# A change to a kernel

A Trainium2 kernel in raw Bass. Each change is traced through the code before it is run; then its result is given, and at the end why.

## The inputs

From the reference program:

~~~python
kernel_name = 'mk_gnn_ffn_d4_gnn_r32_7aec33'
~~~

The reference program's inputs, by name, type and shape:

~~~text
x: float32 [3125, 256]
src: int32 [53125]
dst: int32 [53125]
edge_attr_3: float32 [53125, 3]
edge_weight: float32 [53125]
L0_gnn_W_neigh: float32 [256, 256]
L0_gnn_W_self: float32 [256, 256]
L0_gnn_b_self: float32 [256]
L0_ffn_attention_mask: float32 [8, 1, 1, 128]
L0_ffn_wr: float32 [256, 1]
L0_ffn_br: float32 [1]
L0_ffn_w1: float32 [256, 1024]
L0_ffn_b1: float32 [1024]
L0_ffn_w2: float32 [1024, 256]
L0_ffn_b2: float32 [256]
L1_gnn_W: float32 [256, 256]
L1_gnn_a_src: float32 [8, 32]
L1_gnn_a_dst: float32 [8, 32]
L1_gnn_edge_W: float32 [256, 3]
L1_gnn_edge_b: float32 [256]
L1_gnn_bias: float32 [256]
L1_ffn_gate_w: float32 [256, 8]
L1_ffn_gate_b: float32 [8]
L1_ffn_w1: float32 [8, 256, 1024]
L1_ffn_b1: float32 [8, 1024]
L1_ffn_w2: float32 [8, 1024, 256]
L1_ffn_b2: float32 [8, 256]
L2_gnn_weight_l: float32 [256, 256]
L2_gnn_bias_l: float32 [256]
L2_gnn_weight_r: float32 [256, 256]
L2_gnn_bias_r: float32 [256]
L2_ffn_gamma: float32 [256]
L2_ffn_beta: float32 [256]
L2_ffn_Wr: float32 [256, 8]
L2_ffn_br: float32 [8]
L2_ffn_W1: float32 [8, 256, 512]
L2_ffn_b1: float32 [8, 512]
L2_ffn_W2: float32 [8, 512, 256]
L2_ffn_b2: float32 [8, 256]
L3_gnn_W1: float32 [256, 128]
L3_gnn_b1: float32 [128]
L3_gnn_W2: float32 [128, 256]
L3_gnn_b2: float32 [256]
L3_ffn_W1: float32 [256, 1024]
L3_ffn_b1: float32 [1024]
L3_ffn_Wg: float32 [1024, 8]
L3_ffn_bg: float32 [8]
L3_ffn_Wd: float32 [8, 1024, 256]
L3_ffn_bd: float32 [8, 256]
~~~

## The kernel

This version passes the check below. Parts that the changes do not touch are left out, as marked.

~~~python
import concourse.bass as bass
from concourse import mybir
from concourse.bass import ds
from contextlib import ExitStack
F32, I32, U32 = mybir.dt.float32, mybir.dt.int32, mybir.dt.uint32
ALU, ACT, AX = mybir.AluOpType, mybir.ActivationFunctionType, mybir.AxisListType
P = 128
NODES, D = 3125, 256
EDGES = 53125
NT = 26
ROWS = NT * P
FULL = NODES // P
REST = NODES - FULL * P
ET = 416
# ... lines 15 to 20 left out
LANES = 4
BF16 = mybir.dt.bfloat16
ST = 25
# ... lines 24 to 32 stand in the diff
    def sb(name, shape, dt=F32):
        return stack.enter_context(nc.sbuf_tensor(g.tag + name, shape, dt))
    g.x = sb("x_nodes", [P, NT, D])
    g.xn = sb("xn_nodes", [P, NT, D])
# ... lines 37 to 43 left out
    g.base = sb("pair_base", [1, ET // 2], I32)
    g.ident = sb("identity", [P, P])
    g.iota = sb("iota_row", [P, 2 * P])
    g.ones = sb("ones", [P, P])
    g.node_id = sb("node_id", [P, NT])
    g.eps = sb("eps", [P, 1])
# ... lines 50 to 61 stand in the diff
    with ExitStack() as stack:
        sem = lambda n: nc.alloc_semaphore(g.tag + n)
        x_cleared, idx_loaded = sem("x_cleared"), sem("idx_loaded")
# ... lines 65 to 67 left out
        win_sum, step = sem("win_sum"), sem("window_step")
        wi = stack.enter_context(nc.sbuf_tensor(g.tag + "window_tile", [1, ET], I32))
        df = stack.enter_context(nc.sbuf_tensor(g.tag + "dst_f", [P, ET], F32))
        first = stack.enter_context(nc.sbuf_tensor(g.tag + "pair_first", [1, ET // 2, 2], F32))
# ... lines 72 to 82 left out
        def _(pool):
            nc.gpsimd.memset(g.ident[:, :], 0.0).then_inc(ident0, 1)
            nc.gpsimd.iota(g.iota[:, :], [[1, 2 * P]], base=0, channel_multiplier=0,
                           allow_small_or_imprecise_dtypes=True).then_inc(consts, 1)
            nc.gpsimd.iota(g.node_id[:, :], [[P, NT]], base=0, channel_multiplier=1,
                           allow_small_or_imprecise_dtypes=True).then_inc(consts, 1)
            pool.wait_ge(ident0, 1)
            nc.gpsimd.affine_select(out=g.ident[:, :], in_=g.ident[:, :], compare_op=ALU.not_equal, fill=1.0,
                                    base=0, pattern=[[-1, P]], channel_multiplier=1).then_inc(consts, 1)
        @block.vector
        def _(dve):
# ... lines 94 to 101 left out
            nc.vector.tensor_scalar(g.base[:, :].unsqueeze(2), of_pair(g.dstc[0:1, :]), ROWS - 2 * P, None, ALU.min).then_inc(step, 1)
            dve.wait_ge(win, 1)
            nc.vector.tensor_scalar(first[:, :, :], of_pair(df[0:1, :]).to_broadcast([1, ET // 2, 2]), float(ROWS - 2 * P), None, ALU.min).then_inc(win, 1)
# ... lines 105 to 107 left out
            nc.vector.tensor_tensor(g.local[:, 0:ET], df[:, :], g.ps[0][:, 0:ET], ALU.subtract).then_inc(step, 1)
            dve.wait_ge(step, 4)
        @block.tensor
        def _(pe):
            pe.wait_ge(win, 2)
            pe.wait_ge(consts, 7)
# ... lines 114 to 131 stand in the diff
        place_weights(nc, g, pool, t, t + 1)
def layer_norm(nc, g, table, meanwhile=None, arrived=None):
    with ExitStack() as stack:
# ... lines 135 to 239 left out
def project(nc, g, name, weights, bias, width, stage, finish, chunks=2, meanwhile=None):
# ... lines 241 to 321 left out
def load_weights(nc, g, name, pairs):
    with ExitStack() as stack:
        loaded = nc.alloc_semaphore(g.tag + name + "_loaded")
# ... lines 325 to 330 left out
def loads(nc, g, name, pairs):
    loaded = nc.alloc_semaphore(g.tag + name + "_loaded")
# ... lines 333 to 343 left out
        for lo, hi, piece in zip(g.x_cuts, g.x_cuts[1:], g.x_in):
# ... lines 345 to 349 left out
        sb = lambda n, s: stack.enter_context(nc.sbuf_tensor(g.tag + n, s, F32))
# ... lines 351 to 355 left out
G0 = 8
NG0 = ET // G0
KEYS = 1
def layer0_sums(nc, g, a, table, w_self, b_self, inv):
    key_bytes = nc.dram_tensor("key_bytes", (3, ET * P), BF16).ap()
    with ExitStack() as stack:
        sem = lambda n: nc.alloc_semaphore(g.tag + "sum_" + n)
        sb = lambda n, s, d=F32: stack.enter_context(nc.sbuf_tensor(g.tag + "sum_" + n, s, d))
        gathered = [sem(f"gathered{u}") for u in range(U)]
        key_in = [sem(f"key_in{k}") for k in range(2)]
        zeroed, weights_in, shared = sem("weights_zeroed"), sem("weights_in"), sem("shared")
        cleared, negated, far, hot, summed, added, rows_in_, row_key, stored, step, numbered, last_seen, lined, spread, ones_cast = (sem(n) for n in (
# ... lines 368 to 380 stand in the diff
        high_i = sb("high_i", [P, ET], I32)
        xnt = g.acc[:, :, :].rearrange("p t d -> p (t d)").rearrange("p (c n) -> p c n", c=2)
        block = stack.enter_context(nc.Block(g.tag + "sum_edges"))
# ... lines 384 to 386 left out
        def _(sp):
            sp.dma_start(ri[:, 0, :], a.src_row.rearrange("(k n) -> k n", n=4 * P)).then_inc(rows_in_, 16)
            sp.dma_start(edge_w[:, :], a.edge_weight_cols).then_inc(weights_in, 16)
            sp.dma_start(ri[:, 1, :], a.dst_row[1:1 + ET * P].rearrange("(k n) -> k n", n=4 * P)).then_inc(rows_in_, 16)
            sp.wait_ge(row_key, 8)
# ... lines 392 to 400 stand in the diff
                    if k >= 2:
                        sp.wait_ge(spread, 2 * KEYS * (k - 1))
                    sp.dma_start(key_line[:, k % 2, :], key_bytes[:, c * G0 * P:(c + KEYS) * G0 * P]).then_inc(key_in[k % 2], 16)
                if c >= 2:
# ... lines 405 to 417 stand in the diff
                nc.gpsimd.indirect_dma_start(rows[:, t % U, :], None, table,
                                             bass.IndirectOffsetOnAxis(ap=g.srcc[:, t:t + 1].bitcast(U32), axis=0)).then_inc(gathered[t % U], 16)
# ... lines 420 to 432 stand in the diff
                k = c // KEYS
                if c == 0 and h == 0:
                    pe.wait_ge(ones_cast, 1)
# ... lines 436 to 442 stand in the diff
                if n >= 1:
                    pe.wait_ge(used, n)
                for c in range(2):
                    last = nc.tensor.transpose(g.ps[5][:, c * P:(c + 1) * P], g.xn[:, n, c * P:(c + 1) * P], g.ident[:, :])
                last.then_inc(turned, 1)
            def own_product(n):
                pe.wait_ge(lifted, n + 1)
# ... lines 450 to 454 left out
            nc.tensor.matmul(g.ps[7][:, 0:ET], pick_last[:, :], dstf[:, :], start=True, stop=True).then_inc(last_seen, 1)
# ... lines 456 to 479 left out
        def _(act):
            def far_from(p):
                if p >= 2:
                    act.wait_ge(hot, p - 1)
                for k in range(2):
                    at = slice(k * P, P + 2 * k * P)
# ... lines 486 to 503 left out
        def _(dve):
            base = [nc.vector.alloc_register(g.tag + f"sum_base{u}") for u in range(REGS)]
            nc.vector.tensor_scalar(minus_local[:, :], g.local[:, 0:ET], -1.0, None, ALU.mult).then_inc(negated, 1)
            nc.vector.memset(addends[:, :, 0:1], 1.0).then_inc(step, 1)
            nc.vector.tensor_copy(pick_last[:, :], g.ident[:, P - 1:P].to_broadcast([P, P])).then_inc(step, 1)
            nc.vector.tensor_copy(srcf[:, :], g.srcc[:, 0:ET]).then_inc(step, 1)
            nc.vector.tensor_copy(dstf[:, :], g.dstc[:, :]).then_inc(step, 1)
            nc.vector.memset(ones3[:, :], 1.0).then_inc(ones_cast, 1)
            dve.wait_ge(rows_in_, 32)
            nc.vector.tensor_scalar(ri[:, 2, :], ri[:, 1, :], 4, None, ALU.logical_shift_right).then_inc(row_key, 1)
            nc.vector.tensor_scalar(ri[:, 3, :], ri[:, 1, :], 15, 4, ALU.bitwise_and, ALU.logical_shift_left).then_inc(row_key, 1)
            nc.vector.tensor_scalar(ri[:, 4, :], ri[:, 0, :], 8, None, ALU.logical_shift_right).then_inc(row_key, 1)
            nc.vector.tensor_scalar(ri[:, 5, :], ri[:, 0, :], 255, None, ALU.bitwise_and).then_inc(row_key, 1)
            dve.wait_ge(row_key, 4)
            nc.vector.tensor_tensor(ri[:, 3, :], ri[:, 3, :], ri[:, 4, :], ALU.add).then_inc(row_key, 1)
            nc.vector.tensor_scalar(byte[:, 0, :], ri[:, 2, :], 65536.0, None, ALU.mult).then_inc(row_key, 1)
            nc.vector.tensor_copy(byte[:, 2, :], ri[:, 5, :]).then_inc(row_key, 1)
            dve.wait_ge(row_key, 7)
            nc.vector.tensor_scalar(byte[:, 1, :], ri[:, 3, :], 256.0, None, ALU.mult).then_inc(row_key, 1)
# ... lines 523 to 534 stand in the diff
            nc.vector.tensor_tensor(own[:, :], own[:, :], low[:, :], ALU.mult).then_inc(step, 1)
            nc.vector.tensor_copy(high[:, :], high_i[:, :]).then_inc(step, 1)
            dve.wait_ge(step, 12)
            nc.vector.tensor_tensor(own[:, :], own[:, :], dstf[:, :], ALU.add).then_inc(step, 1)
            nc.vector.scalar_tensor_tensor(out=low[:, :], in0=high[:, :], scalar=-float(P), in1=dstf[:, :], op0=ALU.mult, op1=ALU.add).then_inc(step, 1)
            dve.wait_ge(step, 14)
            nc.vector.scalar_tensor_tensor(out=low_cell[:, :], in0=srcf[:, :], scalar=float(CELLS), in1=own[:, :], op0=ALU.mult, op1=ALU.add).then_inc(step, 1)
            dve.wait_ge(step, 15)
            nc.vector.scalar_tensor_tensor(out=own[:, :], in0=own[:, :], scalar=float(SRC), in1=srcf[:, :], op0=ALU.mult, op1=ALU.add).then_inc(step, 1)
            dve.wait_ge(step, 16)
            nc.vector.tensor_copy(g.cell[:, :], low_cell[:, :]).then_inc(step, 1)
            nc.vector.tensor_copy(g.share_cell[:, :], own[:, :]).then_inc(step, 1)
            dve.wait_ge(weights_in, 16)
            part = lambda k: addends[:, :, k:k + 1].rearrange("p t o -> p (t o)")
            nc.vector.tensor_copy(part(1), edge_w[:, :]).then_inc(step, 1)
            dve.wait_ge(step, 19)
            nc.vector.tensor_tensor(left[:, :], edge_w[:, :], part(1), ALU.subtract).then_inc(step, 1)
            dve.wait_ge(step, 20)
            nc.vector.tensor_copy(part(2), left[:, :]).then_inc(step, 1)
            dve.wait_ge(step, 21)
            nc.vector.tensor_tensor(part(3), left[:, :], part(2), ALU.subtract).then_inc(step, 1)
            dve.wait_ge(step, 22)
            dve.wait_ge(cleared, 2)
            def match(c, part):
                s, cols = c % 2, lambda v: v[:, c * G0:(c + 1) * G0].unsqueeze(2)
                if part in (0, 2):
                    h = part // 2
# ... lines 562 to 569 stand in the diff
                else:
                    nc.vector.tensor_tensor(high_hot[:, s, :, :], g.iota[:, 0:NT].unsqueeze(1).to_broadcast([P, G0, NT]),
                                            cols(high).to_broadcast([P, G0, NT]), ALU.is_equal).then_inc(matched, 1)
            def share(c):
                dve.wait_ge(counted, c + 1)
                at, cols = 4 * G0 * (c % 2), slice(c * G0, (c + 1) * G0)
                sums = g.ps[4][:, at:at + 4 * G0].rearrange("p (t k) -> p t k", k=4)
                nc.vector.tensor_reduce(g.shares[:, cols], sums[:, :, 1:4], AX.X, ALU.add).then_inc(shared, 1)
                nc.vector.scalar_tensor_tensor(out=g.repeats[:, cols].unsqueeze(2), in0=dstf[:, cols].unsqueeze(2), scalar=float(NODES), in1=sums[:, :, 0:1],
                                               op0=ALU.is_lt, op1=ALU.mult).then_inc(shared, 1)
            for t in range(ET):
                if t % (2 * REGS) == 0:
                    n = min(REGS, (ET - t) // 2)
                    nc.vector.reg_load(base[0:n], g.base[0:1, t // 2:t // 2 + n])
                if t % G0 in (1, 4, 5, 6):
# ... lines 585 to 607 left out
def layer0_neighbours(nc, g, w_neigh, inv):
    with ExitStack() as stack:
        product, added = nc.alloc_semaphore(g.tag + "nb_product"), nc.alloc_semaphore(g.tag + "nb_added")
# ... lines 611 to 692 left out
def layer0_ffn(nc, g, a, table):
    scratch = nc.dram_tensor("score_scratch", (ROWS,), F32).ap()
    with ExitStack() as stack:
        sb = lambda n, s: stack.enter_context(nc.sbuf_tensor(g.tag + n, s, F32))
# ... lines 697 to 699 left out
        weights = [(wr[:, :], across(a.l0f_wr)), (br[:, :], across(a.l0f_br)), (w1[:, :, :], rows_in(a.l0f_w1)),
# ... lines 701 to 703 left out
        with ExitStack() as s2:
# ... lines 705 to 707 left out
            above, ahead, same = (s2.enter_context(nc.sbuf_tensor(g.tag + n, [P, NT], F32)) for n in ("above", "ahead", "same"))
            junk = s2.enter_context(nc.sbuf_tensor(g.tag + "rank_junk", [P, 3, ROWS], F32))
            before = s2.enter_context(nc.sbuf_tensor(g.tag + "before", [P, P], F32))
# ... lines 711 to 848 left out
        sb = lambda n, s, d=F32: stack.enter_context(nc.sbuf_tensor(g.tag + n, s, d))
# ... lines 850 to 854 left out
def gat_features(nc, g, a, htable, kept, alpha, dst_chunks, bias):
    parts = nc.dram_tensor("attr_parts", (3, 3 * ET * P), BF16).ap()
    w_parts = nc.dram_tensor("edge_w_parts", (3, 4, D), BF16).ap()
    with ExitStack() as stack:
        sb = lambda n, s, d=F32: stack.enter_context(nc.sbuf_tensor(g.tag + n, s, d))
# ... lines 860 to 1037 left out
        sb = lambda n, s, d=F32: stack.enter_context(nc.sbuf_tensor(g.tag + "s_" + n, s, d))
# ... lines 1039 to 1157 left out
def edge_softmax(nc, g, alpha, dst):
    BIG = 1e30
    by_chunk = alpha[:, :, :].rearrange("p (c i) h -> p i c h", c=CH)
    with ExitStack() as stack:
        sem = lambda n: nc.alloc_semaphore(g.tag + "m_" + n)
        sb = lambda n, s, d=F32: stack.enter_context(nc.sbuf_tensor(g.tag + n, s, d))
        turned, placed, step, diff, ends, wide, expd, shared, back, home, breaks, barred, scanned, opened = (sem(n) for n in (
            "turned", "placed", "step", "diff", "ends", "wide", "exp", "shared", "back", "home", "breaks", "barred", "scanned", "opened"))
# ... lines 1166 to 1169 left out
        dist, same, before = sb("dist", [P, P], I32), sb("same_head", [P, P], I32), sb("chunk_mask", [P, 2, P])
        cand, cand2, carry, same_f, dist_f = sb("cand", [P, 2, P]), sb("cand2", [P, 2, P]), sb("carry", [P, 2]), sb("same_f", [P, P]), sb("dist_f", [P, P])
        goes_on = sb("goes_on", [P, 2, P])
        blank, zeroed = sem("blank"), [sem(f"counts_zeroed{k}") for k in range(LANES)]
# ... lines 1174 to 1238 left out
        def _(dve):
# ... lines 1240 to 1268 left out
            at = lambda r: g.ps[5][:, r * P:(r + 1) * P]
# ... lines 1270 to 1306 left out
def weighted_sum(nc, g, kept, weight, bias):
    with ExitStack() as stack:
        sem = lambda n: nc.alloc_semaphore(g.tag + "w_" + n)
        sb = lambda n, s, d=F32: stack.enter_context(nc.sbuf_tensor(g.tag + "w_" + n, s, d))
# ... lines 1311 to 1348 left out
        def _(act):
            def far_from(p):
                if p >= 2:
                    act.wait_ge(hot, p - 1)
                for k in range(2):
                    at = slice(k * P, P + 2 * k * P)
# ... lines 1355 to 1366 left out
        def _(dve):
            base = [nc.vector.alloc_register(g.tag + f"base{u}") for u in range(REGS)]
# ... lines 1369 to 1402 left out
def route(nc, g, name, logits, picks, capacity, slots, r, src, table, place=None):
    with ExitStack() as stack:
        sem = lambda n: nc.alloc_semaphore(g.tag + name + n)
        sb = lambda n, s, d=F32: stack.enter_context(nc.sbuf_tensor(g.tag + name + n, s, d))
        step, masks, counted, shifted, expd, table_stored, sorted_hot, scaled_hot, inverted, idled = (sem(n) for n in (
            "_step", "_masks", "_counted", "_shifted", "_exp", "_table_stored", "_sorted_hot", "_scaled_hot", "_inverted", "_idled"))
        T, S = r.tiles, 5 if r.weighs else 2
        room = g.acct[:, :, :].rearrange("p c n -> p (c n)").bitcast(BF16)
        piece = lambda k, lo, w: room[:, (k * (P + S * T) + lo) * NT:(k * (P + S * T) + lo + w) * NT].rearrange("p (t n) -> p t n", t=NT)
# ... lines 1412 to 1414 left out
        parts, weight_left = sb("_parts", [P, 3, NT], BF16), sb("_weight_left", [P, NT])
# ... lines 1416 to 1418 left out
        best, first = [sb(f"_best{k}", [P, NT]) for k in range(2)], sb("_first", [P, NT])
        pick = [sb(f"_pick{k}", wide) for k in range(picks)]
        tmp, rest, every, cum, totals, incl = sb("_tmp", wide), sb("_rest", wide), sb("_every", wide), sb("_cum", wide), sb("_totals", wide), sb("_incl", wide)
        zeros, ni, nf, ends = sb("_zeros", [P, NT]), sb("_ni", [P, E], I32), sb("_nf", [P, E]), sb("_ends", [P, E])
# ... lines 1423 to 1469 left out
        def _(dve):
# ... lines 1471 to 1477 left out
            left = logits
            for k in range(picks):
# ... lines 1480 to 1484 left out
                if k + 1 < picks:
                    done(nc.vector.scalar_tensor_tensor(out=rest[:, :, :], in0=pick[k][:, :, :], scalar=-1e30, in1=left[:, :, :],
                                                        op0=ALU.mult, op1=ALU.add))
                    left = rest
# ... lines 1489 to 1580 left out
    sb = lambda n, s, d=F32: stack.enter_context(nc.sbuf_tensor(g.tag + name + n, s, d))
# ... lines 1582 to 1592 left out
    return nc.gpsimd.indirect_dma_start(rows, None, table, bass.IndirectOffsetOnAxis(ap=r.take[:, t:t + 1].bitcast(U32), axis=0))
def put_rows(nc, r, y, t):
    return nc.gpsimd.indirect_dma_start(r.back, bass.IndirectOffsetOnAxis(ap=r.put[:, t:t + 1].bitcast(U32), axis=0), y, None)
# ... lines 1596 to 1633 left out
def norm_gate(nc, g, name, wg, pairs, bias, logits, out, zeros, clears, g_cols=None, b_cols=None, start=None, place=None):
# ... lines 1635 to 1637 left out
    with ExitStack() as stack:
# ... lines 1639 to 1644 left out
        sb = lambda n, sh: stack.enter_context(nc.sbuf_tensor(g.tag + name + n, sh, F32))
# ... lines 1646 to 1747 left out
        def _(dve):
# ... lines 1749 to 1776 left out
            first = 2 if twice else 1
# ... lines 1778 to 1791 left out
def layer1_ffn(nc, g, a, table):
    with ExitStack() as stack:
        sb = lambda n, s, d=F32: stack.enter_context(nc.sbuf_tensor(g.tag + n, s, d))
        wg, bg, logits = sb("gate_w", [P, 2, E]), sb("gate_b", [1, E]), sb("logits", [P, NT, E])
        r = new_route(nc, g, stack, "sw", 1, E * SLOTS, weighs=True)
        with ExitStack() as s2:
            zeros = s2.enter_context(nc.sbuf_tensor(g.tag + "zero_rows", [P, 8 * D], F32))
# ... lines 1799 to 1943 left out
def layer2_ffn(nc, g, a, table):
    with ExitStack() as stack:
        sb = lambda n, s, d=F32: stack.enter_context(nc.sbuf_tensor(g.tag + n, s, d))
# ... lines 1947 to 1953 left out
        weights = ([(w1[:, c, :].rearrange("p (e h) -> p e h", e=E), by_expert(a.l2f_w1, c)) for c in range(2)]
# ... lines 1955 to 1967 left out
        with ExitStack() as s2:
# ... lines 1969 to 1992 left out
            def _(pe):
                own = [nc.tensor.alloc_register(g.tag + f"owner{s}") for s in range(2)]
# ... lines 1995 to 2063 left out
            def _(dve):
                own = [nc.vector.alloc_register(g.tag + f"dve_owner{s}") for s in range(2)]
# ... lines 2066 to 2103 left out
def layer3_ffn(nc, g, a, table):
    NF = H3 // P
    half = H3 // 2
    hidden_rows = nc.dram_tensor("hidden_rows", (NODES, H3), F32).ap()
    with ExitStack() as stack:
        sb = lambda n, s, d=F32: stack.enter_context(nc.sbuf_tensor(g.tag + n, s, d))
        r = new_route(nc, g, stack, "top", 1, T3 * P)
        w1, b1, wd, bd = sb("w1", [P, 2, H3]), sb("b1", [P, NF]), sb("wd", [P, NF, E * D]), g.acc[:, :, :].rearrange("p t d -> p (t d)")[:, 0:E * D]
        with ExitStack() as s1:
            sb1 = lambda n, s: s1.enter_context(nc.sbuf_tensor(g.tag + n, s, F32))
            wg, bg, logits = sb1("wg", [P, NF, E]), sb1("bg", [P, E]), sb1("logits", [P, NT, E])
            weights = [(w1[:, :, :], rows_in(a.l3f_w1)), (b1[:, :], a.l3f_b1_cols), (wg[:, :, :], rows_in(a.l3f_wg)), (bg[:, :], a.l3f_bg.to_broadcast([P, E]))]
            with ExitStack() as s2:
                sem = lambda n: nc.alloc_semaphore(g.tag + "g_" + n)
                xnt = g.acct
                G, NI, COL = 2 * P, ROWS // (2 * P), 32
# ... lines 2120 to 2123 left out
                hidden, active, product, lifted, summed, used, loaded, no_nodes, blank_cols, cols_ready, fold_ready = (sem(n) for n in (
# ... lines 2125 to 2136 left out
                zeros = s2.enter_context(nc.sbuf_tensor(g.tag + "zero_row", [P, D], F32))
# ... lines 2138 to 2161 left out
                def _(pe):
# ... lines 2163 to 2171 left out
                    def router(i):
# ... lines 2173 to 2178 left out
                        for f in range(NF):
                            at = f % 4 * COL
# ... lines 2181 to 2281 left out
        with ExitStack() as s2:
# ... lines 2283 to 2286 left out
            turned, lifted, product, copied = [sem(f"turned{h}") for h in range(2)], [sem(f"lifted{h}") for h in range(2)], sem("product"), sem("copied")
# ... lines 2288 to 2294 left out
            def _(pe):
                own = [nc.tensor.alloc_register(g.tag + f"owner{s}") for s in range(2)]
# ... lines 2297 to 2326 left out
            def _(act):
                for t in range(T3):
# ... lines 2329 to 2331 left out
                    to, of = lift(t, 0)
                    nc.scalar.activation(to, of, ACT.Copy).then_inc(lifted[0], 1)
            @block.vector
            def _(dve):
                own = [nc.vector.alloc_register(g.tag + f"dve_owner{s}") for s in range(2)]
                def lift_pair(i):
                    for t in (2 * i, 2 * i + 1):
# ... lines 2339 to 2341 left out
                        to, of = lift(t, 1)
# ... lines 2343 to 2374 left out
class StepNorm:
# ... lines 2376 to 2388 left out
        for h, (lo, hi) in enumerate(zip(self.cuts, self.cuts[1:])):
# ... lines 2390 to 2394 left out
    def vector(self, dve):
        nc, g = self.nc, self.g
        for h, (lo, hi) in enumerate(zip(self.cuts, self.cuts[1:])):
# ... lines 2398 to 2407 left out
        for t in range(self.BY_ACT, NT):
            nc.vector.tensor_scalar(g.xn[:, t, :], g.x[:, t, :], g.mv[:, t, 0:1], g.rstd[:, t:t + 1],
                                    ALU.subtract, ALU.mult).then_inc(self.by_dve, 1)
def weighted_products(nc, g, a, table, bias, pairs):
    S, w = 6, -(-NODES // 8)
    half = 4 * w
    whole = NODES // P
    with ExitStack() as stack:
        sem = lambda n: nc.alloc_semaphore(g.tag + "b_" + n)
        sb = lambda n, s, d=F32: stack.enter_context(nc.sbuf_tensor(g.tag + "b_" + n, s, d))
        loaded = [sem(f"loaded{k}") for k in range(S)]
        stored, listed, fetched, used, done, lifted, numbered, biased, held = (sem(n) for n in (
            "rows_stored", "listed", "fetched", "used", "done", "lifted", "numbered", "biased", "held"))
        norm = StepNorm(nc, g, "l2_norm", stack, (0, 4, LN_FIRST, NT))
# ... lines 2422 to 2428 stand in the diff
        def _(sp):
            def load(i):
                h, s = order[i]
                sp.dma_start(weights[:, i % S, :], by_row[s * P:(s + 1) * P, h * half:(h + 1) * half]).then_inc(loaded[i % S], 16)
            for lane in g.weights_in:
                sp.wait_ge(lane, 16 * (ET // LANES))
            for i in range(S):
                load(i)
            for dst, src in pairs:
                sp.dma_start(dst, src).then_inc(held, 16)
            sp.wait_ge(numbered, 2)
# ... lines 2440 to 2446 stand in the diff
            sp.dma_start(table.rearrange("(t p) d -> p t d", p=P), g.xn[:, :, :]).then_inc(stored, 16)
            for i in range(S, len(order)):
                sp.wait_ge(used, i - S + 1)
# ... lines 2450 to 2452 left out
        def _(pool):
            nc.gpsimd.memset(idx[:, :, :], 0).then_inc(numbered, 1)
            pool.wait_ge(numbered, 1)
            nc.gpsimd.iota(idx[0:rest, 0, :], [[0, 2]], base=whole * P, channel_multiplier=1).then_inc(numbered, 1)
            pool.wait_ge(stored, 16)
            pool.wait_ge(listed, 16 * (WT - whole))
            for k in range(WT - whole):
                nc.gpsimd.indirect_dma_start(extra[:, k, :], None, table,
# ... lines 2461 to 2480 left out
        def _(act):
            norm.scalar(act)
            for h in range(2):
                for b in range(8):
# ... lines 2485 to 2488 left out
                    at = h * half + b % 4 * w
# ... lines 2490 to 2500 left out
def layer2_sums(nc, g, wl, wr):
    with ExitStack() as stack:
        turned, placed, product, added, stat, aggr = (nc.alloc_semaphore(g.tag + "o_" + n) for n in ("turned", "placed", "product", "added", "stat", "aggr"))
# ... lines 2504 to 2559 left out
        sb = lambda n, s: stack.enter_context(nc.sbuf_tensor(g.tag + n, s, F32))
# ... lines 2561 to 2565 left out
C3 = 128
# ... lines 2567 to 2570 left out
def leave_rest(nc, parts, values, rest, lo, hi):
    return nc.vector.tensor_tensor(rest, values[:, lo:hi], parts[:, 0, lo:hi], ALU.subtract)
def cut_low(nc, parts, rest, lo, hi):
    return nc.vector.tensor_tensor(parts[:, 2, lo:hi], rest, parts[:, 1, lo:hi], ALU.subtract)
class Front:
    def __init__(self, nc, g, a, stack, k):
        sem = lambda n: nc.alloc_semaphore(g.tag + "front_" + n)
        sb = lambda n, s, d=F32: stack.enter_context(nc.sbuf_tensor(g.tag + "front_" + n, s, d))
        self.nc, self.g, self.a, self.k = nc, g, a, k
        (self.loaded, self.stat, self.aggr, self.root, self.inv, self.averaged, self.centred, self.scaled, self.turned, self.lhs_ready, self.product,
         self.evicted, self.high, self.middle, self.rested, self.low, self.listed, self.rooted, self.degrees, self.own_ready, self.owned, self.offset, self.biased) = (sem(n) for n in (
            "loaded", "stat", "aggr", "root", "inv", "averaged", "centred", "scaled", "turned", "lhs_ready", "product",
            "evicted", "high", "middle", "rested", "low", "listed", "rooted", "degrees", "own_ready", "owned", "offset", "biased"))
        self.lhs, self.rest = (v.rearrange("p (s d) -> p s d", s=n) for v, n in ((k.out[:, 0:4 * D], 4), (k.out[:, 4 * D:4 * D + 10 * C3], 2)))
# ... lines 2585 to 2591 stand in the diff
            sp.dma_start(dst, src).then_inc(self.loaded, 16)
    def gpsimd(self, pool):
        nc, g, k = self.nc, self.g, self.k
        nc.gpsimd.iota(k.nodes, [[1, SRC]], base=0, channel_multiplier=0, allow_small_or_imprecise_dtypes=True).then_inc(self.listed, 1)
# ... lines 2596 to 2664 left out
    def vector(self, dve):
# ... lines 2666 to 2684 left out
        def low(c):
# ... lines 2686 to 2697 left out
        nc.vector.tensor_copy(k.own[:, :], g.ident[:, :]).then_inc(self.own_ready, 1)
        for t in range(ST):
# ... lines 2700 to 2704 left out
            nc.vector.tensor_scalar(k.hs[:, t * C3:(t + 1) * C3], g.ps[2 + t % 5][:, 0:C3], self.scale[:, t:t + 1], None, ALU.mult).then_inc(self.evicted, 1)
            if t >= 8 and t % 5 == 3:
                rest(t // 5 - 1)
            if t >= 11 and t % 5 == 1:
                low(t // 5 - 2)
        low(ST // 5 - 2)
# ... lines 2711 to 2717 stand in the diff
                                k.dinv[:, 0:ST].unsqueeze(2).to_broadcast([P, ST, C3]), ALU.mult).then_inc(self.offset, 1)
        dve.wait_ge(self.own_ready, 1)
        dve.wait_ge(self.degrees, 2)
        dve.wait_ge(self.offset, 1)
class Middle:
    def __init__(self, nc, g, stack, k):
        sem = lambda n: nc.alloc_semaphore(g.tag + "mid_" + n)
        self.nc, self.g, self.k = nc, g, k
        self.turned, self.added, self.scaled, self.shifted, self.relued, self.high, self.rested, self.middle, self.low = (sem(n) for n in (
            "turned", "added", "scaled", "shifted", "relued", "high", "rested", "middle", "low"))
        self.rest = k.out[:, 0:8 * C3].rearrange("p (s d) -> p s d", s=2)
        self.span = lambda b: (4 * b * C3, min(4 * b + 4, ST) * C3)
        self.owners_ready, self.owners_count = None, 0
# ... lines 2731 to 2744 left out
    def scalar(self, act):
        nc, hs, parts = self.nc, self.k.hs, self.k.parts
# ... lines 2747 to 2761 left out
    def vector(self, dve):
        nc, g, hs, parts = self.nc, self.g, self.k.hs, self.k.parts
# ... lines 2764 to 2775 left out
        for b in range(BANKS):
            lo, hi = self.span(b)
            r = self.rest[:, b % 2, 0:hi - lo]
            if b >= 2:
                dve.wait_ge(self.low, b - 1)
            dve.wait_ge(self.high, b + 1)
            leave_rest(nc, parts, hs, r, lo, hi).then_inc(self.rested, 1)
            if b + 1 < BANKS:
                shift(b + 1)
            dve.wait_ge(self.middle, b + 1)
            cut_low(nc, parts, r, lo, hi).then_inc(self.low, 1)
def count_products(nc, g, name, lead, parts, owners, out, own=None):
    S = 5
    with ExitStack() as stack:
        sem = lambda n: nc.alloc_semaphore(g.tag + name + n)
        sb = lambda n, s, d=F32: stack.enter_context(nc.sbuf_tensor(g.tag + name + n, s, d))
# ... lines 2792 to 2804 stand in the diff
            for lane in g.counts_in:
                sp.wait_ge(lane, 16 * (ET // LANES))
            for s in range(ST):
                if s >= S:
                    sp.wait_ge(used, s - S + 1)
                sp.dma_start(counts[:, s % S, :], g.counts[s * P * CELLS:(s + 1) * P * CELLS, :].rearrange("(p n) o -> p (n o)", p=P)).then_inc(loaded[s % S], 16)
        @block.tensor
        def _(pe):
            lead.tensor(pe)
            for s in range(ST):
                pe.wait_ge(loaded[s % S], 16 * (s // S + 1))
                lead.parts_ready(pe, s)
                if own is not None and s == ST - 1:
                    for t in range(ST):
                        w = min(P, NODES - t * P)
                        for k in range(3):
                            nc.tensor.matmul(g.ps[t // 4][:, t % 4 * P:t % 4 * P + w], parts[:, k, t * P:(t + 1) * P], own[:, 0:w], start=False, stop=False)
                for k in range(3):
                    for b in range(BANKS):
                        last = nc.tensor.matmul(g.ps[b][:, 0:cells(b)], parts[:, k, s * P:(s + 1) * P], counts[:, s % S, b * 512:b * 512 + cells(b)],
# ... lines 2825 to 2831 stand in the diff
                pe.wait_ge(lead.owners_ready, lead.owners_count)
            for k in range(3):
                if k < 2:
                    pe.wait_ge(cut, k + 1)
# ... lines 2836 to 2844 stand in the diff
        def _(act):
# ... lines 2846 to 2855 stand in the diff
                act.wait_ge(done, b + 1)
                nc.scalar.activation(out[:, b * 512:(b + 1) * 512], g.ps[b][:, :], ACT.Copy).then_inc(out_ready, 1)
        @block.gpsimd
        def _(pool):
            lead.gpsimd(pool)
        @block.vector
        def _(dve):
# ... lines 2863 to 2869 stand in the diff
                dve.wait_ge(done, b + 1)
                nc.vector.tensor_copy(out[:, b * 512:(b + 1) * 512], g.ps[b][:, :]).then_inc(out_ready, 1)
            dve.wait_ge(done, BANKS)
            nc.vector.tensor_tensor(out[:, tail:NODES], out[:, tail:NODES], g.ps[BANKS - 1][:, 0:NODES - tail], ALU.add).then_inc(out_ready, 1)
def layer3_gnn(nc, g, a, table):
    with ExitStack() as stack:
        sb = lambda n, s, d=F32: stack.enter_context(nc.sbuf_tensor(g.tag + n, s, d))
# ... lines 2877 to 2883 stand in the diff
        w2, dinv, out = k.w2, k.dinv, k.out
        count_products(nc, g, "gcn_sum1", lambda stack: Front(nc, g, a, stack, k), k.parts, k.owners, k.out)
        count_products(nc, g, "gcn_sum2", lambda stack: Middle(nc, g, stack, k), k.parts, k.owners, k.out, own=k.own)
        with ExitStack() as s2:
            product, placed = nc.alloc_semaphore(g.tag + "end_product"), nc.alloc_semaphore(g.tag + "end_placed")
# ... lines 2889 to 2926 left out
    one = lambda u: n(u.reshape(1, -1))
# ... lines 2928 to 2965 left out
~~~

## The check

Each version is built for the chip and then run in the instruction-level simulator with its race detector on. The run must end, and the outputs must be finite and agree with the reference within bounds. A version can fail by a data race, a semaphore race, a deadlock, NaN or inf, wrong values, a read of memory that it has not written, or a refusal by the build. The simulator fills memory that was never written with NaN and refuses most reads of bytes that still belong to an earlier tile. The race detector takes semaphore waits and drains, with what follows from them, as order. Queue order serves between TensorE's matmuls and transposes, except in the row-tile case below; on another engine it does not order a compute instruction's write after an earlier compute instruction's read, whatever the distance. It also counts as data races, when nothing orders them, two engines on one PSUM bank and 32-partition quadrant, reads included; two matmuls from different row tiles of one tiling mode into one bank and quadrant; and two Pool instructions in which different Q7 cores both read or both write the same 16 partitions, the cores being counted from each operand's start partition. A wait on an engine's compute instruction covers its earlier compute instructions. Most reads of SBUF or PSUM bytes last written under another tensor's name are refused, padding included.

## Change 1, to the kernel above

~~~diff
--- before.py
+++ after.py
@@ -24,9 +24,10 @@
 SRC = ST * P
 BANKS = 7
 REGS = 32
-CELLS = BANKS * 512
-TC = ET // 4
-WT = CELLS // P
+GROUPS = ET // 2
+CELLS = 3344
+TC = GROUPS // 2
+WT = -(-(NODES + GROUPS) // P)
 class Core:
     pass
 def tensors(nc, g, stack):
@@ -50,12 +51,12 @@
     g.stats = sb("ln_stats", [P, NT, 6])
     g.mv = sb("ln_mean_var", [P, NT, 2])
     g.rstd = sb("ln_rstd", [P, NT])
-    g.first_dst = sb("first_dst", [TC, 4])
+    g.first_dst = sb("first_dst", [TC, 2])
     g.cell, g.repeats = sb("count_cell", [P, ET], I32), sb("repeats", [P, ET], BF16)
     g.counts = nc.dram_tensor("edge_counts", (SRC * CELLS, 1), BF16).ap()
     g.counts_in = [nc.alloc_semaphore(f"counts_in{k}") for k in range(LANES)]
     g.share_cell, g.shares = sb("share_cell", [P, ET], I32), sb("shares", [P, ET])
-    g.weights = nc.dram_tensor("edge_weights", (CELLS * SRC, 1), F32).ap()
+    g.weights = nc.dram_tensor("edge_weights", (WT * P * SRC, 1), F32).ap()
     g.weights_in = [nc.alloc_semaphore(f"weights_in{k}") for k in range(LANES)]
     g.ps = [stack.enter_context(nc.psum_tensor(f"bank{b}", [P, 512], F32)) for b in range(8)]
 def load_graph(nc, g, a):
@@ -114,18 +115,20 @@
             nc.tensor.matmul(g.ps[0][:, 0:ET], g.ones[0:1, :], first[0:1, :, :].rearrange("o p k -> o (p k)"), start=True, stop=True).then_inc(win_sum, 1)
 def landed(eng, lanes, t):
     eng.wait_ge(lanes[t % LANES], 16 * (t // LANES + 1))
+def sent(u):
+    return u % GROUPS * 2 + u // GROUPS
 def place_counts(nc, g, pool, lo, hi):
     for t in range(lo, hi):
         if t >= LANES:
             landed(pool, g.counts_in, t - LANES)
-        nc.gpsimd.indirect_dma_start(g.counts, bass.IndirectOffsetOnAxis(ap=g.cell[:, t:t + 1].bitcast(U32), axis=0),
-                                     g.repeats[:, t:t + 1], None).then_inc(g.counts_in[t % LANES], 16)
+        nc.gpsimd.indirect_dma_start(g.counts, bass.IndirectOffsetOnAxis(ap=g.cell[:, sent(t):sent(t) + 1].bitcast(U32), axis=0),
+                                     g.repeats[:, sent(t):sent(t) + 1], None).then_inc(g.counts_in[t % LANES], 16)
 def place_weights(nc, g, pool, lo, hi):
     for t in range(lo, hi):
         if t >= LANES:
             landed(pool, g.weights_in, t - LANES)
-        nc.gpsimd.indirect_dma_start(g.weights, bass.IndirectOffsetOnAxis(ap=g.share_cell[:, t:t + 1].bitcast(U32), axis=0),
-                                     g.shares[:, t:t + 1], None).then_inc(g.weights_in[t % LANES], 16)
+        nc.gpsimd.indirect_dma_start(g.weights, bass.IndirectOffsetOnAxis(ap=g.share_cell[:, sent(t):sent(t) + 1].bitcast(U32), axis=0),
+                                     g.shares[:, sent(t):sent(t) + 1], None).then_inc(g.weights_in[t % LANES], 16)
 def place_weights_beside(nc, g, pool, lo, hi, signal, first, steps):
     for t in range(lo, hi):
         pool.wait_ge(signal, first + (t - lo) * steps // (hi - lo))
@@ -368,13 +371,13 @@
             "cleared", "negated", "far", "hot", "tile_summed", "tile_added", "rows_in", "row_key", "stored", "step", "numbered", "last_seen", "lined", "spread", "ones_cast"))
         matched, counted, turned, lifted, product, used, done = (sem(n) for n in (
             "matched", "counted", "turned", "lifted", "product", "used", "done"))
-        zeros = sb("zeros", [P, SRC // 2])
+        zeros = sb("zeros", [P, SRC // 4])
         edge_w, left, addends = sb("edge_w", [P, ET]), sb("edge_w_left", [P, ET]), sb("addends", [P, ET, 4], BF16)
         rows, onehot, dist = sb("rows", [P, U, D]), sb("onehot", [P, 4, 3 * P]), sb("dist", [P, 2, 3 * P])
         minus_local = sb("minus_local", [P, ET])
         ri, byte = sb("rows_i", [TC, 6, 4 * P], I32), sb("row_bytes", [TC, 3, 4 * P], BF16)
         key_line, ones3 = sb("key_line", [3, 2, KEYS * G0 * P], BF16), sb("ones3", [3, P], BF16)
-        same = sb("same", [P, 2, G0, P], BF16)
+        same = sb("same", [P, 2, 2, G0, P], BF16)
         low_hot, high_hot = sb("low_hot", [P, 2, G0, P], BF16), sb("high_hot", [P, 2, G0, NT], BF16)
         pick_last = sb("pick_last", [P, P])
         srcf, dstf, key, own, low, low_cell, high = (sb(n, [P, ET]) for n in ("srcf", "dstf", "key", "own", "low", "low_cell", "high"))
@@ -392,9 +395,9 @@
             for k in range(3):
                 sp.dma_start(key_bytes[k, :].rearrange("(k n) -> k n", n=4 * P), byte[:, k, :]).then_inc(stored, 16)
             sp.wait_ge(stored, 48)
-            half = SRC // 2
+            piece = SRC // 4
             by_row = g.weights.rearrange("(r n) o -> r (n o)", n=SRC)
-            clears = [(by_row[k * P:(k + 1) * P, h * half:(h + 1) * half], zeros[:, :]) for k in range(WT) for h in range(2)]
+            clears = [(by_row[k * P:(k + 1) * P, h * piece:(h + 1) * piece], zeros[:, :]) for k in range(WT) for h in range(4)]
             for c in range(NG0):
                 if c % KEYS == 0:
                     k = c // KEYS
@@ -405,13 +408,14 @@
                     sp.wait_ge(counted, c - 1)
                 if c == 0:
                     sp.wait_ge(cleared, 2)
-                sp.dma_start(*clears[c]).then_inc(zeroed, 16)
-            for to, of in clears[NG0:]:
+                for to, of in clears[2 * c:2 * c + 2]:
+                    sp.dma_start(to, of).then_inc(zeroed, 16)
+            for to, of in clears[2 * NG0:]:
                 sp.dma_start(to, of).then_inc(zeroed, 16)
             sp.wait_ge(zeroed, 16 * len(clears))
         @block.gpsimd
         def _(pool):
-            nc.gpsimd.iota(own[:, :], [[1, ET]], base=NODES, channel_multiplier=0, allow_small_or_imprecise_dtypes=True).then_inc(numbered, 1)
+            nc.gpsimd.iota(own[:, :], [[1, GROUPS], [0, 2]], base=NODES, channel_multiplier=0, allow_small_or_imprecise_dtypes=True).then_inc(numbered, 1)
             for t in range(ET):
                 if t >= U:
                     pool.wait_ge(summed, (t - U) // 2 + 1)
@@ -420,13 +424,14 @@
         @block.tensor
         def _(pe):
             def count(c):
-                pe.wait_ge(matched, 4 * (c + 1))
+                pe.wait_ge(matched, 6 * (c + 1))
                 if c >= 2:
                     pe.wait_ge(shared, 2 * (c - 1))
                 for k in range(G0):
                     t = c * G0 + k
                     at = 4 * (t % (2 * G0))
-                    nc.tensor.matmul(g.ps[4][:, at:at + 4], same[:, c % 2, k, :], addends[:, t, :], start=True, stop=True)
+                    for i in range(2):
+                        nc.tensor.matmul(g.ps[4][:, at:at + 4], same[:, c % 2, i, k, :], addends[:, t - t % 2 + i, :], start=(i == 0), stop=(i == 1))
                     last = nc.tensor.matmul(g.ps[6][:, 0:NT], low_hot[:, c % 2, k, :], high_hot[:, c % 2, k, :], start=(t == 0), stop=(t == ET - 1))
                 last.then_inc(counted, 1)
             def spread_keys(c, h):
@@ -436,7 +441,7 @@
                 if c % KEYS == 0 and h == 0:
                     pe.wait_ge(key_in[k % 2], 16 * (k // 2 + 1))
                 if c + h >= 1:
-                    pe.wait_ge(matched, 4 * c + 1 if h else 4 * c - 1)
+                    pe.wait_ge(matched, 6 * c + 2 if h else 6 * c - 1)
                 at = (c % KEYS * 2 + h) * 4 * P
                 nc.tensor.matmul(g.ps[7][:, :], ones3[0:3, :], key_line[0:3, k % 2, at:at + 4 * P], start=True, stop=True).then_inc(spread, 1)
             def turn(n):
@@ -523,12 +528,14 @@
             nc.vector.memset(zeros[:, :], 0.0).then_inc(cleared, 1)
             nc.vector.memset(g.acct[:, :, :], 0.0).then_inc(cleared, 1)
             nc.vector.tensor_scalar(high_i[:, :], g.dstc[:, :], 7, None, ALU.logical_shift_right).then_inc(step, 1)
-            nc.vector.tensor_copy(g.first_dst[:, :], ri[:, 1, :].rearrange("k (c n) -> k c n", c=4)[:, :, 0]).then_inc(step, 1)
-            nc.vector.memset(low[:, 0:1], 0.0).then_inc(step, 1)
+            nc.vector.tensor_copy(g.first_dst[:, :], ri[:, 1, :].rearrange("k (c n) -> k c n", c=4)[:, 0::2, 0]).then_inc(step, 1)
+            nc.vector.memset(low[:, 0:2], 0.0).then_inc(step, 1)
             dve.wait_ge(step, 7)
             nc.vector.scalar_tensor_tensor(out=key[:, :], in0=dstf[:, :], scalar=4096.0, in1=srcf[:, :], op0=ALU.mult, op1=ALU.add).then_inc(step, 1)
             dve.wait_ge(last_seen, 1)
-            nc.vector.tensor_tensor(low[:, 1:ET], dstf[:, 1:ET], g.ps[7][:, 0:ET - 1], ALU.is_equal).then_inc(step, 1)
+            in_groups = lambda v: v.rearrange("p (q k) -> p q k", k=2)
+            nc.vector.tensor_tensor(in_groups(low[:, 2:ET]), in_groups(dstf[:, 2:ET]),
+                                    in_groups(g.ps[7][:, 0:ET - 2])[:, :, 1:2].to_broadcast([P, GROUPS - 1, 2]), ALU.is_equal).then_inc(step, 1)
             dve.wait_ge(numbered, 1)
             nc.vector.tensor_tensor(own[:, :], own[:, :], dstf[:, :], ALU.subtract).then_inc(step, 1)
             dve.wait_ge(step, 10)
@@ -562,8 +569,12 @@
                     if c >= 2:
                         dve.wait_ge(counted, c - 1)
                     dve.wait_ge(spread, 2 * c + h + 1)
-                    nc.vector.tensor_tensor(same[:, s, 4 * h:4 * h + 4, :], g.ps[7][:, :].rearrange("p (t n) -> p t n", n=P),
-                                            key[:, c * G0 + 4 * h:c * G0 + 4 * h + 4].unsqueeze(2).to_broadcast([P, 4, P]), ALU.is_equal).then_inc(matched, 1)
+                    in_groups = lambda v: v.rearrange("p (q k) -> p q k", k=2)
+                    for i in range(2):
+                        nc.vector.tensor_tensor(same[:, s, i, 4 * h:4 * h + 4, :].rearrange("p (q k) n -> p q (k n)", k=2),
+                                                g.ps[7][:, :].rearrange("p (q n) -> p q n", q=2),
+                                                in_groups(key[:, c * G0 + 4 * h:c * G0 + 4 * h + 4])[:, :, i:i + 1].to_broadcast([P, 2, 2 * P]),
+                                                ALU.is_equal).then_inc(matched, 1)
                 elif part == 1:
                     nc.vector.tensor_tensor(low_hot[:, s, :, :], g.iota[:, 0:P].unsqueeze(1).to_broadcast([P, G0, P]),
                                             cols(low).to_broadcast([P, G0, P]), ALU.is_equal).then_inc(matched, 1)
@@ -2422,7 +2433,7 @@
         weights, extra, idx = sb("weights", [P, S, half]), sb("extra", [P, WT - whole, D]), sb("idx", [P, WT - whole, 2], I32)
         block = stack.enter_context(nc.Block(g.tag + "weighted_products"))
         by_row = g.weights.rearrange("(r n) o -> r (n o)", n=SRC)
-        first = a.dst_row[1:1 + ET * P].rearrange("(t n) -> t n", n=P)[:, 0:2]
+        first = a.dst_row[1:1 + ET * P].rearrange("(t n) -> t n", n=2 * P)[:, 0:2]
         rest = NODES - whole * P
         order = [(h, s) for h in range(2) for s in range(WT)]
         @block.sync
@@ -2440,7 +2451,7 @@
             sp.dma_start(idx[rest:P, 0, :], first[0:P - rest, :]).then_inc(listed, 16)
             for k in range(1, WT - whole):
                 lo = P - rest + (k - 1) * P
-                n = min(P, ET - lo)
+                n = min(P, GROUPS - lo)
                 sp.dma_start(idx[0:n, k, :], first[lo:lo + n, :]).then_inc(listed, 16)
             norm.normed(sp, norm.BY_ACT - 1)
             norm.normed(sp, NT - 1)
@@ -2585,7 +2596,7 @@
         self.scale = sb("scale", [P, NT])
         self.cuts = (0, 5, 15, ST)
         self.chunks = [(5 * c * C3, 5 * (c + 1) * C3) for c in range(ST // 5)]
-        self.owners_ready, self.owners_count = self.owned, 4
+        self.owners_ready, self.owners_count = self.owned, 2
     def sync(self, sp):
         k, a = self.k, self.a
         for dst, src in ((k.w1[:, :, :], rows_in(a.l3g_w1)), (k.w2[:, :], a.l3g_w2), (k.b1[:, :], across(a.l3g_b1)), (k.b2[:, :], a.l3g_b2.to_broadcast([P, D]))):
@@ -2711,7 +2722,7 @@
         rest(ST // 5 - 1)
         low(ST // 5 - 1)
         dve.wait_ge(self.listed, 1)
-        for c in range(4):
+        for c in range(2):
             nc.vector.tensor_scalar(k.owners[:, c, :], k.nodes[0:TC, :], g.first_dst[:, c:c + 1], None, ALU.is_equal).then_inc(self.owned, 1)
         dve.wait_ge(self.loaded, 64)
         nc.vector.tensor_tensor(k.shift.rearrange("p (t d) -> p t d", d=C3), k.b1[:, :].unsqueeze(1).to_broadcast([P, ST, C3]),
@@ -2792,13 +2803,13 @@
         loaded = [sem(f"_loaded{k}") for k in range(S)]
         used, lifted, turned, cut, left, done, out_ready = (sem(n) for n in (
             "_used", "_lifted", "_turned", "_cut", "_left", "_done", "_out_ready"))
-        counts, extra = sb("_counts", [P, S, CELLS], BF16), sb("_extra", [P, ET])
-        extra_parts, extra_rest = sb("_extra_parts", [TC, 3, 4 * C3], BF16), g.xn[0:TC, 0:2, :].rearrange("p t d -> p (t d)")
+        counts, extra = sb("_counts", [P, S, CELLS], BF16), sb("_extra", [P, GROUPS])
+        extra_parts, extra_rest = sb("_extra_parts", [TC, 3, 2 * C3], BF16), g.xn[0:TC, 0, :]
         lead = lead(stack)
         block = stack.enter_context(nc.Block(g.tag + name))
         tail = 512 * (BANKS - 1)
         width = lambda b: 512 if b < BANKS - 1 else NODES - tail
-        cells = lambda b: 512 if b < BANKS - 1 else NODES + ET - tail
+        cells = lambda b: 512 if b < BANKS - 1 else NODES + GROUPS - tail
         @block.sync
         def _(sp):
             lead.sync(sp)
@@ -2825,7 +2836,7 @@
                                                 start=(s == 0 and k == 0), stop=(s == ST - 1 and k == 2 and b == BANKS - 1))
                 last.then_inc(used, 1)
             pe.wait_ge(lifted, 2)
-            for c in range(4):
+            for c in range(2):
                 last = nc.tensor.transpose(g.ps[7][0:TC, c * P:(c + 1) * P], extra[:, c * TC:(c + 1) * TC], g.ident[:, :])
             last.then_inc(turned, 1)
             if lead.owners_ready is not None:
@@ -2836,9 +2847,9 @@
                 else:
                     pe.wait_ge(left, 2)
                 for b in range(BANKS):
-                    for c in range(4):
+                    for c in range(2):
                         last = nc.tensor.matmul(g.ps[b][:, 0:width(b)], extra_parts[:, k, c * C3:(c + 1) * C3], owners[:, c, b * 512:b * 512 + width(b)],
-                                                start=(b == BANKS - 1 and k == 0 and c == 0), stop=(k == 2 and c == 3))
+                                                start=(b == BANKS - 1 and k == 0 and c == 0), stop=(k == 2 and c == 1))
                     if k == 2:
                         last.then_inc(done, 1)
         @block.scalar
@@ -2846,10 +2857,10 @@
             first = NODES - tail
             lead.scalar(act)
             act.wait_ge(used, ST)
-            nc.scalar.activation(extra[:, :].rearrange("p (c k) -> p k c", c=4), g.ps[BANKS - 1][:, first:first + ET].rearrange("p (k c) -> p k c", c=4), ACT.Copy).then_inc(lifted, 1)
+            nc.scalar.activation(extra[:, :].rearrange("p (c k) -> p k c", c=2), g.ps[BANKS - 1][:, first:first + GROUPS].rearrange("p (k c) -> p k c", c=2), ACT.Copy).then_inc(lifted, 1)
             nc.scalar.activation(out[:, tail:SRC], g.ps[BANKS - 1][:, 0:SRC - tail], ACT.Copy).then_inc(lifted, 1)
             act.wait_ge(turned, 1)
-            nc.scalar.activation(extra_parts[:, 0, :], g.ps[7][0:TC, :], ACT.Copy).then_inc(cut, 1)
+            nc.scalar.activation(extra_parts[:, 0, :], g.ps[7][0:TC, 0:2 * C3], ACT.Copy).then_inc(cut, 1)
             act.wait_ge(left, 1)
             nc.scalar.activation(extra_parts[:, 1, :], extra_rest[:, :], ACT.Copy).then_inc(cut, 1)
             for b in range(0, BANKS - 1, 2):
@@ -2863,7 +2874,7 @@
             lead.vector(dve)
             dve.wait_ge(turned, 1)
             dve.wait_ge(cut, 1)
-            nc.vector.tensor_tensor(extra_rest[:, :], g.ps[7][0:TC, :], extra_parts[:, 0, :], ALU.subtract).then_inc(left, 1)
+            nc.vector.tensor_tensor(extra_rest[:, :], g.ps[7][0:TC, 0:2 * C3], extra_parts[:, 0, :], ALU.subtract).then_inc(left, 1)
             dve.wait_ge(cut, 2)
             nc.vector.tensor_tensor(extra_parts[:, 2, :], extra_rest[:, :], extra_parts[:, 1, :], ALU.subtract).then_inc(left, 1)
             for b in range(1, BANKS - 1, 2):
@@ -2877,7 +2888,7 @@
         k = Core()
         k.w1, k.w2, k.b1, k.b2 = sb("w1", [P, 2, C3]), sb("w2", [P, D]), sb("b1", [P, C3]), sb("b2", [P, D])
         k.dinv, k.dinv2, k.own = sb("dinv", [P, NT]), sb("dinv2", [P, NT]), sb("own", [P, P], BF16)
-        k.owners, k.parts = sb("owners", [TC, 4, SRC], BF16), sb("parts", [P, 3, ST * C3], BF16)
+        k.owners, k.parts = sb("owners", [TC, 2, SRC], BF16), sb("parts", [P, 3, ST * C3], BF16)
         k.nodes, k.hs = g.acct[:, 0, 0:SRC], g.acct[:, 1, :]
         sums = g.acc[:, :, :].rearrange("p t d -> p (t d)")
         k.out, k.shift = sums[:, 0:SRC], sums[:, ROWS:ROWS + SRC]
~~~

### Trace

1. Hunks in order.
- Constants: GROUPS=208, CELLS 3584→3344, TC=104 as before, WT=ceil(3333/128)=27.
- `first_dst` [104,2]; `g.weights` 27·128·3200 elements; `g.counts` SRC·3344.
- `sent(u)` reorders the columns in `place_counts` and `place_weights`.
- `zeros` [P,800]; `same` [P,2,2,8,128] bf16.
- `clears`: 108 pieces of 800 columns, two per trip, semaphore `zeroed`.
- `own` iota: NODES + t//2.
- `count`: `matched` 6(c+1), two-matmul groups in ps[4].
- `spread_keys`: new `matched` thresholds for ps[7].
- `first_dst` copy, `low` memset and compare by pair.
- `match`: two compares per half.
- `weighted_products`: `first` by 256 edges, n bounded by GROUPS.
- `Front`: two owners, `owned` count 2.
- `count_products`: `extra` [P,208], `extra_parts` [104,3,256], `extra_rest`, `cells`, loops of 2, ps[7] columns 0:256.
- `k.owners` [104,2,SRC].

2. `matched` counts. `t % G0 in (1, 4, 5, 6)` gives four parts per c; the mapping is left out. The old thresholds 4c+1 and 4c−1 fit the order part 0, 1, 2, 3. New increments are 2, 1, 2, 1: after part 0 6c+2, part 1 6c+3, part 2 6c+5, part 3 6c+6.
Does `spread_keys` overwrite ps[7] under a reader? (0,1) waits for 2: both compares of half 0. (1,0) waits for 5: both compares of half 1 of c=0. (51,1) waits for 308=6·51+2. `count(51)` waits for 312=6·52, which is reached. All increments come from VectorE, one source. Both new compares follow `dve.wait_ge(spread, 2 * c + h + 1)` and `dve.wait_ge(counted, c - 1)`, which guards slot s of `same`. The two writes go to disjoint i.

3. Compare operands. Output `same[:, s, i, 4h:4h+4, :]` is contiguous, 512 elements, viewed [P,2,256]. The first input is ps[7] as [P,2,256], the only PSUM input. The key is [P,2,1] broadcast to 256. So same[i,k][p,n] = 1 when edge n of tile t has the key of edge p in tile i of the same pair. All 2·8 slices are written before `count`.

4. ps[4] groups. For tile t the matmul contracts over p: the sum over i of same[i,k]ᵀ·addends[t−t%2+i] gives count and weight parts over both tiles of the pair. Does a second `start` break an open group? The Trainium skill, "PSUM — Partial Sum Buffer", says a first matmul clears the bits of the whole bank on the 32-partition quadrants that it writes, data kept. Here i=0 starts, i=1 accumulates at once on the same four columns, and the next start follows a closed group. The ps[6] group is another bank. Counts reach at most 256, exact in bf16. The waits against `share` reads are not altered by this hunk.

5. Cell assignment. ps[7][:,t] is the dst of partition 127 of tile t. For group q=1..207, both columns 2q, 2q+1 are compared with column 2(q−1)+1, the last edge of the previous group. Shapes: low[:,2:416] is 414=207·2; ps[7][:,0:414] the same. `low[:, 0:2]` is set to zero. The `step` increments number as before, so waits 7, 10, 12 hold. own = dst + low·(NODES+q−dst): continuing edges use cell 3125+q, at most 3332 < 3344. The iota pattern has 208·2=416 elements. `first_dst[k,c]` = first dst of tile 4k+2c = group 2k+c, which equals the continued dst when dst is sorted. Column NODES itself belongs to group 0 and no continuing edge uses it.

6. Scatter order. A duplicate key in both tiles of a pair now writes the same cell, with the same value, from two DMAs. Are they ordered? sent(u)=2u for u<208, and 2(u−208)+1 after. Tiles 2q and 2q+1 are issued at u=q and u=q+208. At issue u, `landed(pool, lanes, t - LANES)` has been waited for every index up to u−4, so u=q has fully landed long before q+208. Different groups use different cells for a shared dst: the owning group uses dst, later ones their extra cell. Padding: the key rows come from `src_row` and `dst_row`, and the padding values and layout are left out. 53248−53125=123 padded edges lie in the last tile only if they trail. The lane totals stay 16·104. Apart from `place_weights_beside`, the callers of `place_counts` and `place_weights` are left out; u=4 now reads column 8, so a caller overlapping `share` would matter, and no printed line shows one. The Pool body of `layer0_sums` as printed holds only iota and gathers.

7. Clears of weights. `clears` has 27·4=108 entries; the loop over 52 trips sends 104, the tail 4; the wait is 16·108=1728. Rows 0..3455 by 3200 columns are covered, which is the whole new tensor. Source [P,800] matches `piece`=800. share_cell = own·3200+src ≤ 3332·3200+3199, inside 3456·3200 and below 2^24. The count cell is src·3344+own < 10.7M, also exact.

8. Clearing of counts. `g.counts` shrinks to 3200·3344 = 10,700,800 elements. The zeroing (`counts_zeroed` lanes in `edge_softmax`) is left out and unchanged. 3344=16·209, against 3584=16·224. Whether its pieces tile the new size is not printed, so nothing is concluded.

9. `weighted_products`. whole=24, rest=53, WT−whole=3. `first` is [208,2]. idx[53:128,0] takes first[0:75], so row 3125+q maps to group q. k=1: lo=75, n=128. k=2: lo=203, n=5. That makes three DMAs, 48=16·(WT−whole), which matches `listed`. Of the remaining idx entries, idx[0:53,0] comes from the iota and the others are zero from the memset, and weight rows 3333..3455 are zero. `order` has 54 entries; `used` follows `len(order)` in the printed wait. The matmul loop is left out.

10. `count_products` loads and banks. tail=3072, cells(6)=3333−3072=261; the read of `counts` ends at column 3333 ≤ 3344. Each row is 6688 bytes contiguous. ScalarE reads ps[6][:,53:261] for `extra`, all written. `out[:, tail:SRC]` reads 0:128, inside 261. The rearrange places group 2k+c at extra[c·104+k], which matches `first_dst[k,c]` and `owners[:,c,:]`.

11. Transposes and parts. Two transposes write ps[7][0:104,0:256]; both readers now take 0:256 only. `extra_rest` = xn[0:104,0,:] is [104,256], written by the subtract before ScalarE reads it after `left` 1. ScalarE's ps[7] read is ordered before VectorE's by `dve.wait_ge(cut, 1)`. `owned` gets two increments and the wait is 2. The closing matmuls use c·128 slices within 256; the start on bank 6 follows `pe.wait_ge(lifted, 2)`, and `done` still gets one increment per bank.

12. Space. `same` grows 4096 bytes per partition; `zeros` shrinks 3200; `first_dst` shrinks 8: a net 888 bytes in `layer0_sums`. The total cannot be formed. In layer 3, `counts`, `extra`, `extra_parts` and `owners` all shrink.

13. Weighing. No printed line gives a fault: counts, shapes and index maps agree throughout. The riskiest new access is the pair of scatters into one cell, closed by `landed(pool, g.counts_in, t - LANES)` together with `sent`. Open points lie in omitted lines: the zeroing of the resized counts, the callers of the scatters, and the small space growth. The forecast is a pass.

Verdict before the run: it passes the check (chance of passing: 77 in 100).

### Result

The version passed the check. It also gave the right result on a Trainium2 chip.

## Why change 1 passed

A near version failed with a data race:

~~~text
RaceCondition: Single-core race (core 0)
WRITE(edge_weights) without proper synchronization with prior op WRITE(edge_weights) that updates weights_in0 to 432, but this WRITE only waited on weights_in0 >= 416. Both are SDMA packets (numbered per (queue, engine) ring, over the whole run, in the order their producers registered them): prior is packet #520 on SWDGE queue 0 (qPoolDynamic) engine 14; current is packet #521 on SWDGE queue 0 (qPoolDynamic) engine 0: different SDMA engines of one queue, and nothing but a waited semaphore orders packets across engines. Remedy: wait the earlier DMA's semaphore before issuing the later one, or k [cut]
[cut]
~~~

From that version to this one:

~~~diff
--- before.py
+++ after.py
@@ -116,16 +116,18 @@
 def landed(eng, lanes, t):
     eng.wait_ge(lanes[t % LANES], 16 * (t // LANES + 1))
+def sent(u):
+    return u % GROUPS * 2 + u // GROUPS
 def place_counts(nc, g, pool, lo, hi):
     for t in range(lo, hi):
         if t >= LANES:
             landed(pool, g.counts_in, t - LANES)
-        nc.gpsimd.indirect_dma_start(g.counts, bass.IndirectOffsetOnAxis(ap=g.cell[:, t:t + 1].bitcast(U32), axis=0),
-                                     g.repeats[:, t:t + 1], None).then_inc(g.counts_in[t % LANES], 16)
+        nc.gpsimd.indirect_dma_start(g.counts, bass.IndirectOffsetOnAxis(ap=g.cell[:, sent(t):sent(t) + 1].bitcast(U32), axis=0),
+                                     g.repeats[:, sent(t):sent(t) + 1], None).then_inc(g.counts_in[t % LANES], 16)
 def place_weights(nc, g, pool, lo, hi):
     for t in range(lo, hi):
         if t >= LANES:
             landed(pool, g.weights_in, t - LANES)
-        nc.gpsimd.indirect_dma_start(g.weights, bass.IndirectOffsetOnAxis(ap=g.share_cell[:, t:t + 1].bitcast(U32), axis=0),
-                                     g.shares[:, t:t + 1], None).then_inc(g.weights_in[t % LANES], 16)
+        nc.gpsimd.indirect_dma_start(g.weights, bass.IndirectOffsetOnAxis(ap=g.share_cell[:, sent(t):sent(t) + 1].bitcast(U32), axis=0),
+                                     g.shares[:, sent(t):sent(t) + 1], None).then_inc(g.weights_in[t % LANES], 16)
 def place_weights_beside(nc, g, pool, lo, hi, signal, first, steps):
     for t in range(lo, hi):
~~~

The change lets the two tiles of a pair share cells: `own` is numbered by `[[1, GROUPS], [0, 2]]` and `same` spans both tiles. An edge key found in tiles 2q and 2q+1 is therefore scattered to one cell of `g.weights` or `g.counts` by two DMAs.

The only printed wait of a weight scatter on an earlier one is `landed(pool, g.weights_in, t - LANES)`, four issues back. With `g.share_cell[:, t:t + 1]` the pair's tiles are adjacent issues and neither waits for the other. The message fits: a prior write "updates weights_in0 to 432", the later one waited only for 416. Lane 0 reaches 432 at t=104 and 416 at t=100, so the pair is likely tiles 104 and 105.

The deciding rule is in the message: only a waited semaphore orders packets across engines. The Trainium skill, "DMA: Bandwidth & Descriptors", agrees that nothing else orders DMAs across the 16 engines.

`sent(u)` issues tile 2q at u=q and tile 2q+1 at u=q+208. By issue u every index up to u−4 has been waited for, so the first write has landed. Before the change each tile had cells of its own, so four lanes sufficed. No run of the near version on a chip is shown; both writes likely carry the same value.

The trace in hindsight. Step 6 decided it: shared cells within a pair, ordered by `sent` together with `landed`.

Steps resting on left-out lines: 2 (the mapping of parts, inferred from the old thresholds), 5 (sorted dst), 6 (padding, callers of the scatters), 8 (zeroing of `g.counts`), 9 (the matmul loop), 12 (the space total). The passing check and the right result on the chip settle these for this input: the resized counts were cleared, the callers fed the reordered columns in time, and the 888 added bytes fit.

To carry over. When a change merges tiles so that two indirect scatters can name the same DRAM cell, find the issue index of each and check that the earlier one's completion semaphore is waited for before the later one is issued. A lane wait several issues back does not cover adjacent scatters.
